# A change to a kernel

A Trainium2 kernel in Tile for eight cores. Each change is traced through the code before it is run; then its result is given, and at the end why.

## The inputs

From the reference program:

~~~python
kernel_name = 'mk_macaron_d1_jaxref_r8_8e3625'
~~~

The reference program's inputs, by name, type and shape, before any split over the cores:

~~~text
L0_attn_hidden_states: bfloat16 [8, 256, 128]
L0_attn_Wq: bfloat16 [128, 128]
L0_attn_Wk: bfloat16 [128, 128]
L0_attn_Wv: bfloat16 [128, 128]
L0_attn_Wg: bfloat16 [128, 128]
L0_attn_Wo: bfloat16 [128, 128]
L0_attn_lepe_w: bfloat16 [128, 1, 5]
L0_attn_lepe_b: bfloat16 [128]
L0_ffn_Wr: bfloat16 [128, 8]
L0_ffn_br: bfloat16 [8]
L0_ffn_W1: bfloat16 [8, 128, 512]
L0_ffn_b1: bfloat16 [8, 512]
L0_ffn_W2: bfloat16 [8, 512, 128]
L0_ffn_b2: bfloat16 [8, 128]
~~~

## The kernel

This version passes the check below.

~~~python
import numpy as np
import concourse.bass as bass
import concourse.tile as tile
from concourse import mybir
BF = mybir.dt.bfloat16
F32 = mybir.dt.float32
U32 = mybir.dt.uint32
ALU = mybir.AluOpType
ACTF = mybir.ActivationFunctionType
AX = mybir.AxisListType
ET = mybir.EngineType
P = 128
S = 256
E = 8
EPS = 1e-5
def input_shard_spec():
    return {"L0_attn_hidden_states": (("core_a", "core_b", "hbm"), None, None)}
def _tables():
    import ml_dtypes
    ident = np.eye(P, dtype=np.float32)
    rt = np.zeros((P, P), np.float32)
    for h in range(8):
        for j in range(8):
            rt[h * 16 + 8 + j, h * 16 + j] = -1.0
            rt[h * 16 + j, h * 16 + 8 + j] = 1.0
    inv = 1.0 / 10000.0 ** (np.arange(0, 16, 2, dtype=np.float32) / 16)
    fr = np.arange(S, dtype=np.float32)[:, None] * inv[None, :]
    emb = np.concatenate([fr, fr], axis=-1)
    cos, sin = np.cos(emb), np.sin(emb)
    cosT = np.tile(cos.T, (8, 1)) * 0.25
    sinT = np.tile(sin.T, (8, 1)) * 0.25
    tk = np.stack([cos, sin], axis=1).reshape(2, P, 32).transpose(1, 0, 2)
    tf = np.stack([cos[:, :8], sin[:, :8]], axis=1).reshape(P, 2, 16)
    head = np.arange(P) // 16
    mask = (head[:, None] == head[None, :]).astype(np.float32)
    mask8 = (head[:, None] == np.arange(8)[None, :]).astype(np.float32)
    sel8 = ((np.arange(P) % 8)[:, None] == (np.arange(16) % 8)[None, :]).astype(np.float32)
    iota8 = np.tile(np.arange(8, dtype=np.float32), (P, 1))
    sub = ident.copy()
    sub[P - 1, :] = -1.0
    sub[P - 1, P - 1] = 0.0
    cb = np.concatenate([sub, ident, rt, tk.reshape(P, 64), mask], axis=1)
    quad = (np.arange(P)[:, None] // 32 == np.arange(4)[None, :]).astype(np.float32)
    cf = np.concatenate([iota8, quad, ident, tf.reshape(P, 32), mask8, sel8, cosT, sinT], axis=1)
    return np.ascontiguousarray(cb.astype(ml_dtypes.bfloat16)), np.ascontiguousarray(cf.astype(np.float32))
def kernel(tc: tile.TileContext, ins: dict, outs: list) -> None:
    nc = tc.nc
    x_d = ins["L0_attn_hidden_states"]
    out = outs[0]
    cb_np, cf_np = _tables()
    cb_d = nc.inline_tensor(cb_np, name="cb")
    cf_d = nc.inline_tensor(cf_np, name="cf")
    with (
        tc.sbuf_pool(name="w", bufs=1) as wp,
        tc.sbuf_pool(name="a", bufs=1) as ap,
        tc.sbuf_pool(name="h", bufs=8) as hp,
        tc.psum_pool(name="ph", bufs=4) as php,
        tc.psum_pool(name="py", bufs=2) as pyp,
        tc.psum_pool(name="pm", bufs=1) as pmp,
        tc.psum_pool(name="pj", bufs=1) as pjp,
        tc.manual_schedule(engines={ET.PE, ET.DVE, ET.Activation, ET.SP, ET.Pool}),
    ):
        x = ap.tile([P, 2, P], BF, name="x")
        nc.sync.dma_start(out=x[:], in_=x_d[:, :, :].rearrange("o (p t) d -> p (o t) d", t=2))
        zt = wp.tile([P, 512], BF, name="zt")
        nc.vector.memset(zt[:], 0.0)
        b2 = wp.tile([P, P], BF, name="b2")
        nc.gpsimd.memset(b2[:], 0.0)
        cb = wp.tile([P, cb_np.shape[1]], BF, name="cb")
        cf = wp.tile([P, cf_np.shape[1]], F32, name="cf")
        sub = cb[:, 0:128]
        ident = cb[:, 128:256]
        irt = cb[:, 128:384]
        tok_t = cb[:, 384:448]
        mask = cb[:, 448:576]
        iota8 = cf[:, 0:8]
        quad = cf[:, 8:12]
        ident32 = cf[:, 12:140]
        tokf = cf[:, 140:172]
        mask8 = cf[:, 172:180]
        sel16 = cf[:, 180:196]
        trigT = cf[:, 196:708].rearrange("p (a s) -> p a s", a=2)
        W1r = wp.tile([P, E, 512], BF, name="W1r")
        W1b = wp.tile([P, E, 512], BF, name="W1b")
        W1 = wp.tile([P, E, 512], BF, name="W1")
        W2 = wp.tile([P, E, 4, P], BF, name="W2")
        w1_d = ins["L0_ffn_W1"]
        w2_d = ins["L0_ffn_W2"]
        wr_d = ins["L0_ffn_Wr"]
        Wrr = wp.tile([P, E], BF, name="Wrr")
        Wrb = wp.tile([P, E], BF, name="Wrb")
        Wrh = wp.tile([P, E], BF, name="Wrh")
        Wrl = wp.tile([P, E], BF, name="Wrl")
        Wraw = wp.tile([P, 5, P], BF, name="Wraw")
        lw = wp.tile([P, 5], BF, name="lw")
        lb = wp.tile([P, 1], BF, name="lb")
        nc.vector.memset(Wrb[:], 0.0)
        nc.scalar.dma_start(out=cb[:, 0:256], in_=cb_d[:, 0:256])
        nc.gpsimd.dma_start(out=Wrr[0 : P - 1, :], in_=wr_d[0 : P - 1, :])
        nc.gpsimd.dma_start(out=Wrr[P - 1 : P, :], in_=ins["L0_ffn_br"][:].rearrange("(o e) -> o e", o=1))
        nc.gpsimd.dma_start(out=Wrb[0 : P - 1, :], in_=wr_d[P - 1 : P, :].to_broadcast([P - 1, E]))
        nc.gpsimd.dma_start(
            out=W1[P - 1 : P, :, :], in_=ins["L0_ffn_b1"][:, :].rearrange("(o e) h -> o e h", o=1)
        )
        for i in range(4):
            nc.gpsimd.dma_start(out=b2[32 * i : 32 * i + E, :], in_=ins["L0_ffn_b2"][:, :])
        nc.gpsimd.dma_start(out=lw[:], in_=ins["L0_attn_lepe_w"][:, :, :].rearrange("c o k -> c (o k)"))
        nc.gpsimd.dma_start(out=lb[:], in_=ins["L0_attn_lepe_b"][:].rearrange("(c o) -> c o", o=1))
        def ld1(e):
            nc.sync.dma_start(out=W1r[:, e, :], in_=w1_d[e, :, :])
            if e not in (1, 3):
                nc.sync.dma_start(out=W1b[:, e, :], in_=w1_d[e, P - 1 : P, :].to_broadcast([P, 512]))
        def ld2(e):
            nc.sync.dma_start(out=W2[:, e, :, :], in_=w2_d[e, :, :].rearrange("(p c) d -> p c d", c=4))
        ld1(0)
        ld1(1)
        ld2(0)
        nc.sync.dma_start(out=cf[:, 0:12], in_=cf_d[:, 0:12])
        ld1(2)
        ld1(3)
        ld2(1)
        ld1(4)
        ld1(5)
        ld2(2)
        ld1(6)
        ld2(3)
        ld1(7)
        for e in range(4, E):
            ld2(e)
        nc.sync.dma_start(out=cb[:, 256:], in_=cb_d[:, 256:])
        nc.sync.dma_start(out=cf[:, 12:196], in_=cf_d[:, 12:196])
        for i, n in ((1, "Wk"), (2, "Wv"), (3, "Wg"), (0, "Wq"), (4, "Wo")):
            nc.sync.dma_start(out=Wraw[:, i, :], in_=ins["L0_attn_" + n][:, :])
        nc.sync.dma_start(out=cf[:, 196:], in_=cf_d[:, 196:])
        ones = wp.tile([P, P], BF, name="ones")
        nc.gpsimd.memset(ones[:], 1.0)
        ctok = wp.tile([P, 8], BF, name="ctok")
        nc.gpsimd.memset(ctok[:], float(S) / P)
        xn1 = ap.tile([P, 2, P], BF, name="xn1")
        xn3 = ap.tile([P, 2, P], BF, name="xn3")
        nc.vector.memset(xn1[:, :, P - 1 :], 1.0)
        nc.gpsimd.memset(xn3[:, :, P - 1 :], 1.0)
        aT = ap.tile([P, S + 4], BF, name="aT")
        nc.gpsimd.memset(aT[:, 0:2], 0.0)
        nc.gpsimd.memset(aT[:, 2 + S :], 0.0)
        junk = pjp.tile([P, 512], F32, name="junk")
        def warm(n, w=512):
            for _ in range(n):
                nc.tensor.matmul(junk[:, 0:w], lhsT=zt[:, 0:P], rhs=zt[:, 0:w], start=True, stop=True)
        def sub_w1(e):
            nc.vector.tensor_tensor(
                out=W1[0 : P - 1, e, :], in0=W1r[0 : P - 1, e, :], in1=W1b[0 : P - 1, e, :], op=ALU.subtract
            )
        half = ap.tile([P, 2], F32, name="half")
        nc.gpsimd.memset(half[:], -0.5)
        class LN:
            def __init__(self, nm, src, dst, width):
                self.src, self.dst, self.w = src, dst, width
                self.st = ap.tile([P, 2, 6], F32, name=nm + "st")
                self.mv = ap.tile([P, 2, 2], F32, name=nm + "mv")
                self.sd = ap.tile([P, 2], F32, name=nm + "sd")
                self.rs = ap.tile([P, 2], F32, name=nm + "rs")
            def stats(self, t):
                nc.vector.bn_stats(self.st[:, t, :], self.src[t])
            def aggr(self, t):
                nc.vector.bn_aggr(self.mv[:, t, :], self.st[:, t, :])
            def sqrt(self, t0, t1):
                nc.scalar.activation(self.sd[:, t0:t1], self.mv[:, t0:t1, 1], ACTF.Sqrt, bias=EPS)
            def rsqrt(self, t0, t1):
                nc.gpsimd.tensor_scalar(self.sd[:, t0:t1], self.mv[:, t0:t1, 1], EPS, None, op0=ALU.add)
                nc.gpsimd.tensor_tensor(
                    out=self.rs[:, t0:t1], in0=self.sd[:, t0:t1], in1=half[:, t0:t1], op=ALU.pow
                )
            def center(self, t, xc):
                nc.vector.tensor_scalar(
                    xc[:, 0 : self.w], self.src[t][:, 0 : self.w], self.mv[:, t, 0:1], None, op0=ALU.subtract
                )
            def scale(self, t, xc):
                nc.vector.tensor_scalar(
                    self.dst[:, t, 0 : self.w], xc[:, 0 : self.w], self.rs[:, t : t + 1], None, op0=ALU.mult
                )
            def recip(self, t0, t1):
                nc.vector.reciprocal(self.rs[:, t0:t1], self.sd[:, t0:t1])
            def norm(self, t):
                nc.vector.tensor_scalar(
                    self.dst[:, t, 0 : self.w], self.src[t][:, 0 : self.w],
                    self.mv[:, t, 0:1], self.rs[:, t : t + 1], op0=ALU.subtract, op1=ALU.mult,
                )
        class Router:
            def __init__(self, nm, xT):
                self.xT = xT
                mk = lambda s, n, d=F32: ap.tile(s, d, name=nm + n)
                self.mx = mk([P, 2, E], "mx")
                self.ix = mk([P, 2, E], "ix", U32)
                self.th = mk([P, 2, E], "th")
                self.om = mk([P, 2, E + 1], "om")
                nc.gpsimd.memset(self.om[:, :, E:], -2.0 * E)
                self.eq = mk([P, 2, E], "eq")
                self.sm = mk([P, 2], "sm")
                self.ixf = mk([P, 2], "ixf")
                self.gate = mk([P, 2, E], "gate")
                self.gb = mk([P, 2, 32], "gb", BF)
                self.g4 = mk([P, 2, 32], "g4", BF)
                self.gT = mk([P, 2, P], "gT", BF)
                nc.gpsimd.memset(self.gb[:], 0.0)
            def logits(self, ts):
                pool, name = {1: (pmp, "pm"), 0: (pyp, "py")}[ts[0]] if len(ts) == 1 else (pjp, "junk")
                self.pl = pool.tile([P, 2, E], F32, name=name)
                for t in ts:
                    sl = self.xT[:, t * P : (t + 1) * P]
                    nc.tensor.matmul(self.pl[:, t, :], lhsT=sl, rhs=Wrh[:], start=True, stop=False)
                    nc.tensor.matmul(self.pl[:, t, :], lhsT=sl, rhs=Wrl[:], start=False, stop=True)
            def steps(self, ts, joint):
                r = slice(ts[0], ts[-1] + 1)
                n = len(ts)
                om, th, pl, sm, eq = self.om, self.th, self.pl, self.sm, self.eq
                bc = lambda v: v.rearrange("p (t o) -> p t o", o=1).to_broadcast([P, n, E])
                def top():
                    for t in ts:
                        nc.vector.max(self.mx[:, t, :], pl[:, t, :])
                    if joint:
                        for t in ts:
                            nc.vector.max_index(self.ix[:, t, :], self.mx[:, t, :], pl[:, t, :])
                        nc.vector.tensor_tensor(out=th[:, r, :], in0=pl[:, r, :], in1=bc(self.mx[:, r, 0]), op=ALU.subtract)
                def index():
                    if not joint:
                        for t in ts:
                            nc.vector.max_index(self.ix[:, t, :], self.mx[:, t, :], pl[:, t, :])
                def tanh():
                    if joint:
                        nc.scalar.activation(th[:, r, :], th[:, r, :], ACTF.Tanh, scale=-1.0)
                    else:
                        for t in ts:
                            nc.scalar.activation(
                                th[:, t, :], pl[:, t, :], ACTF.Tanh, bias=self.mx[:, t, 0:1], scale=-1.0
                            )
                def ixf():
                    nc.vector.tensor_copy(self.ixf[:, r], self.ix[:, r, 0])
                def equal():
                    nc.vector.tensor_tensor(
                        out=eq[:, r, :], in0=iota8.rearrange("p (o e) -> p o e", o=1).to_broadcast([P, n, E]),
                        in1=bc(self.ixf[:, r]), op=ALU.is_equal,
                    )
                def gates():
                    for dst in (self.gate[:, r, :], self.gb[:, r, 0:E]):
                        nc.vector.tensor_tensor(out=dst, in0=eq[:, r, :], in1=bc(sm[:, r]), op=ALU.mult)
                return [
                    top,
                    tanh,
                    index,
                    ixf,
                    equal,
                    lambda: nc.vector.tensor_scalar(om[:, r, 0:E], th[:, r, :], 0.25, 0.25, op0=ALU.mult, op1=ALU.add),
                    lambda: nc.vector.reciprocal(om[:, r, 0:E], om[:, r, 0:E]),
                    lambda: nc.vector.tensor_reduce(sm[:, r], om[:, r, :], axis=AX.X, op=ALU.add),
                    lambda: nc.vector.reciprocal(sm[:, r], sm[:, r]),
                    gates,
                ]
            def gT_dve(self, ts=(0, 1)):
                r = slice(ts[0], ts[-1] + 1)
                nc.vector.transpose(
                    self.g4[:, r, :].rearrange("p t r -> p (t r)"), self.gb[:, r, :].rearrange("p t r -> p (t r)")
                )
            def gT_pool(self, ts=(0, 1)):
                r, n = slice(ts[0], ts[-1] + 1), len(ts)
                nc.gpsimd.tensor_tensor(
                    out=self.gT[:, r, :].rearrange("p t (i r) -> p t i r", i=4),
                    in0=self.g4[:, r, :].rearrange("p t (o r) -> p t o r", o=1).to_broadcast([P, n, 4, 32]),
                    in1=quad.rearrange("p (o i u) -> p o i u", o=1, u=1).to_broadcast([P, n, 4, 32]),
                    op=ALU.mult,
                )
            def b2_pe(self, ts, pool=pmp, name="pm"):
                self.pbb = pool.tile([P, 2, P], F32, name=name)
                for t in ts:
                    nc.tensor.matmul(self.pbb[:, t, :], lhsT=self.gT[:, t, :], rhs=b2[:], start=True, stop=True)
            def b2_add(self, acc, ts):
                a, b = ts[0], ts[-1] + 1
                nc.vector.tensor_tensor(out=acc[:, a:b, :], in0=self.pbb[:, a:b, :], in1=acc[:, a:b, :], op=ALU.add)
        xT1 = ap.tile([P, S], BF, name="xT1")
        xT3 = ap.tile([P, S], BF, name="xT3")
        r1 = Router("r1", xT1)
        r3 = Router("r3", xT3)
        x1 = ap.tile([P, 2, P], F32, name="x1")
        ln1 = LN("l1", [x[:, 0, :], x[:, 1, :]], xn1, P - 1)
        warm(7)
        ln1.stats(0)
        ln1.stats(1)
        ln1.aggr(0)
        ln1.sqrt(0, 1)
        ln1.aggr(1)
        ln1.sqrt(1, 2)
        ln1.recip(0, 1)
        ln1.recip(1, 2)
        ln1.norm(0)
        ln1.norm(1)
        sub_w1(0)
        pt = [pyp.tile([P, P], BF, name="py") for t in range(2)]
        for t in range(2):
            nc.tensor.transpose(pt[t][:], xn1[:, t, :], ident)
        ps1 = php.tile([P, 512], F32, name="ph")
        nc.tensor.matmul(ps1[:], lhsT=sub, rhs=W1r[:, 1, :], start=True, stop=True)
        nc.scalar.activation(zt[0:1, 0:1], zt[0:1, 0:1], ACTF.Gelu)
        nc.scalar.copy(W1[0 : P - 1, 1, :], ps1[0 : P - 1, :])
        wr32 = wp.tile([P, E], F32, name="wr32")
        for t in range(2):
            nc.vector.tensor_copy(xT1[:, t * P : (t + 1) * P], pt[t][:])
        nc.vector.tensor_tensor(out=wr32[:], in0=Wrr[:], in1=Wrb[:], op=ALU.subtract)
        nc.vector.tensor_scalar(Wrh[:], wr32[:], 0.5, None, op0=ALU.mult)
        nc.vector.scalar_tensor_tensor(Wrl[:], wr32[:], 0.5, Wrh[:], op0=ALU.mult, op1=ALU.subtract)
        hs = {}
        def up1(e, halves=(0, 1)):
            if 0 in halves:
                hs[e] = hp.tile([P, 4, S], BF, name="h1")
            h = hs[e]
            for hf in halves:
                ph = php.tile([P, 2, S], F32, name="ph")
                for c in range(2):
                    nc.tensor.matmul(
                        ph[:, c, :], lhsT=W1[:, e, 2 * hf + c :: 4], rhs=xT1[:], start=True, stop=True
                    )
                nc.scalar.activation(h[:, 2 * hf : 2 * hf + 2, :], ph[:], ACTF.Gelu)
        def down1(e):
            h = hs.pop(e)
            if e % 2:
                py = [pjp.tile([P, P], F32, name="junk"), pmp.tile([P, P], F32, name="pm")]
            else:
                py = [pyp.tile([P, P], F32, name="py") for t in range(2)]
            for t in range(2):
                for c in range(4):
                    nc.tensor.matmul(
                        py[t][:], lhsT=h[:, c, t * P : (t + 1) * P], rhs=W2[:, e, c, :],
                        start=(c == 0), stop=(c == 3),
                    )
            return py
        def comb1(e, py, ts=(0, 1)):
            for t in ts:
                nc.vector.scalar_tensor_tensor(
                    x1[:, t, :], py[t][:], r1.gate[:, t, e : e + 1], (x if e == 0 else x1)[:, t, :],
                    op0=ALU.mult, op1=ALU.add,
                )
        diag = wp.tile([P, 5, P], BF, name="diag")
        W4 = wp.tile([P, 4, P], BF, name="W4")
        Wqo = wp.tile([P, 4, P], BF, name="Wqo")
        Wl = wp.tile([P, 4, P], BF, name="Wl")
        Wk32 = wp.tile([P, 2, P], F32, name="Wk32")
        up1(0)
        r1.logits((0, 1))
        st = r1.steps((0, 1), True)
        st[0]()
        st[1]()
        sub_w1(2)
        up1(1)
        st[2]()
        st[3]()
        ps3 = php.tile([P, 512], F32, name="ph")
        nc.tensor.matmul(ps3[:], lhsT=sub, rhs=W1r[:, 3, :], start=True, stop=True)
        def copy_w3(hf):
            part = lambda ap: ap.rearrange("p (k c) -> p k c", c=4)[:, :, 2 * hf : 2 * hf + 2]
            nc.vector.tensor_copy(part(W1[0 : P - 1, 3, :]), part(ps3[0 : P - 1, :]))
        py0 = down1(0)
        up1(2)
        st[5]()
        st[4]()
        st[6]()
        copy_w3(0)
        st[7]()
        copy_w3(1)
        st[8]()
        sub_w1(4)
        st[9]()
        up1(3, (0,))
        py1 = down1(1)
        up1(3, (1,))
        up1(4)
        sub_w1(5)
        r1.gT_dve()
        r1.gT_pool()
        for j in range(5):
            nc.gpsimd.tensor_tensor(
                out=diag[:, j, :], in0=ident, in1=lw[:, j : j + 1].to_broadcast([P, P]), op=ALU.mult
            )
        comb1(0, py0)
        comb1(1, py1)
        pick = wp.tile([P, 2, 2, P], F32, name="pick")
        nc.gpsimd.memset(pick[:], 0.0)
        for a in range(2):
            nc.gpsimd.tensor_copy(pick[:, :, a, a::2], ident32.rearrange("p (t j) -> p t j", t=2))
        sub_w1(6)
        up1(5, (0,))
        py2 = down1(2)
        up1(5, (1,))
        r1.b2_pe((0, 1), php, "ph")
        r1.b2_add(x1, (0, 1))
        sub_w1(7)
        comb1(2, py2)
        py3 = down1(3)
        up1(6)
        up1(7)
        comb1(3, py3)
        for e in range(4, E):
            py = down1(e)
            if e < E - 1:
                comb1(e, py)
        pwa = php.tile([P, 4, P], F32, name="ph")
        nc.tensor.matmul(pwa[:, 0:2, :], lhsT=Wraw[:, 1, :], rhs=irt, start=True, stop=True)
        nc.tensor.matmul(pwa[:, 2, :], lhsT=Wraw[:, 2, :], rhs=ident, start=True, stop=True)
        nc.tensor.matmul(pwa[:, 3, :], lhsT=Wraw[:, 3, :], rhs=ident, start=True, stop=True)
        pwc = php.tile([P, 4, P], F32, name="ph")
        nc.tensor.matmul(pwc[:], lhsT=Wraw[:, 2, :], rhs=diag[:, 0:4, :], start=True, stop=True)
        pwb = php.tile([P, 4, P], F32, name="ph")
        nc.tensor.matmul(pwb[:, 0:2, :], lhsT=Wraw[:, 0, :], rhs=irt, start=True, stop=True)
        nc.tensor.matmul(pwb[:, 2, :], lhsT=Wraw[:, 4, :], rhs=ident, start=True, stop=True)
        nc.tensor.matmul(pwb[:, 3, :], lhsT=Wraw[:, 2, :], rhs=diag[:, 4, :], start=True, stop=True)
        xa = ap.tile([P, 2, P], F32, name="xa")
        ln2 = LN("l2", [x1[:, 0, :], x1[:, 1, :]], xa, P)
        comb1(E - 1, py, (0,))
        comb1(E - 1, py, (1,))
        ln2.stats(0)
        ln2.stats(1)
        ln2.aggr(0)
        ln2.sqrt(0, 1)
        ln2.aggr(1)
        ln2.sqrt(1, 2)
        ln2.recip(0, 1)
        ln2.recip(1, 2)
        ln2.norm(0)
        ln2.norm(1)
        nc.scalar.copy(W4[:], pwa[:])
        nc.scalar.copy(Wqo[:], pwb[:])
        pwo = [pjp.tile([P, P], F32, name="junk"), pmp.tile([P, P], F32, name="pm")]
        def resid(t):
            for a in range(2):
                nc.tensor.matmul(pwo[t][:], lhsT=pick[:, t, a, :], rhs=x1[:, a, :], start=(a == 0), stop=False)
        resid(0)
        resid(1)
        pts = [php.tile([P, P], F32, name="ph"), pyp.tile([P, P], F32, name="py")]
        pCK = pyp.tile([P, 32], F32, name="py")
        pC = pCK[:, 0:16].rearrange("p (a j) -> p a j", a=2)
        for t in range(2):
            nc.tensor.transpose(pts[t][:], xa[:, t, :], ident32)
        for t in range(2):
            nc.tensor.matmul(
                pCK[:, 0:16], lhsT=xa[:, t, :], rhs=tokf[:, t * 16 : t * 16 + 16], start=(t == 0), stop=(t == 1)
            )
        aTf = aT[:, 2 : 2 + S]
        aL = ap.tile([P, S], BF, name="aL")
        Cs = ap.tile([P, 2, 2, 8], BF, name="Cs")
        km = ap.tile([P, 2, 2, P], BF, name="km")
        vv = ap.tile([P, 2, P], BF, name="vv")
        kvb = ap.tile([P, P], BF, name="kvb")
        qm32 = ap.tile([P, 2, 2, P], F32, name="qm32")
        qmb = ap.tile([P, 2, 2, P], BF, name="qmb")
        qml = ap.tile([P, 2, 2, P], BF, name="qml")
        ks = ap.tile([P, 1], F32, name="ks")
        kj = ap.tile([P, 16], F32, name="kj")
        ksh = ap.tile([P, 8], BF, name="ksh")
        ksl = ap.tile([P, 8], BF, name="ksl")
        gS = ap.tile([P, S], BF, name="gS")
        lgT = ap.tile([P, S], BF, name="lgT")
        rec = ap.tile([P, 2, 8], F32, name="rec")
        ot = ap.tile([P, 2, P], BF, name="ot")
        oT = ap.tile([P, 2, P], BF, name="oT")
        tok = [slice(t * P, (t + 1) * P) for t in range(2)]
        nc.vector.tensor_copy(Wl[:], pwc[:])
        for t in range(2):
            nc.scalar.copy(aTf[:, t::2], pts[t][:])
            nc.vector.tensor_tensor(out=aL[:, t::2], in0=pts[t][:], in1=aTf[:, t::2], op=ALU.subtract)
        pk = []
        k32 = ap.tile([P, 2, P], F32, name="k32")
        def kproj(t):
            pkt = php.tile([P, 2, P], F32, name="ph")
            nc.tensor.matmul(pkt[:], lhsT=aTf[:, tok[t]], rhs=W4[:, 0:2, :], start=True, stop=True)
            pk.append(pkt)
        def kmul(t):
            if t:
                nc.scalar.copy(k32[:], pk[t][:])
            (nc.vector, nc.gpsimd)[t].tensor_tensor(
                out=km[:, t, :, :].rearrange("p a (h d) -> p a h d", h=8),
                in0=(pk[0], k32)[t][:].rearrange("p a (h d) -> p a h d", h=8),
                in1=tok_t[:, t * 32 : t * 32 + 32].rearrange("p (a o d) -> p a o d", a=2, o=1)
                .to_broadcast([P, 2, 8, 16]),
                op=ALU.mult,
            )
        pv = pyp.tile([P, 2, P], F32, name="py")
        pqs = []
        def qproj(t):
            pq = php.tile([P, 2, P], F32, name="ph")
            pqs.append(pq)
            for a in range(2):
                nc.tensor.matmul(pq[:, a, :], lhsT=Wqo[:, a, :], rhs=aTf[:, tok[t]], start=True, stop=False)
                nc.tensor.matmul(pq[:, a, :], lhsT=Wqo[:, a, :], rhs=aL[:, tok[t]], start=False, stop=True)
        def qmul(t):
            nc.vector.tensor_tensor(out=qm32[:, t, :, :], in0=pqs[t][:], in1=trigT[:, :, tok[t]], op=ALU.mult)
        kproj(0)
        kproj(1)
        nc.scalar.copy(Cs[:, :, 0, :], pC)
        kmul(0)
        kmul(1)
        nc.vector.tensor_tensor(out=Cs[:, :, 1, :], in0=pC, in1=Cs[:, :, 0, :], op=ALU.subtract)
        qproj(0)
        for u in range(2):
            nc.tensor.matmul(pv[:, u, :], lhsT=aTf[:, tok[u]], rhs=W4[:, 2, :], start=True, stop=True)
        qproj(1)
        for a in range(2):
            nc.tensor.matmul(pCK[:, 16:32], lhsT=W4[:, a, :], rhs=Cs[:, a, :, :], start=(a == 0), stop=(a == 1))
        qmul(0)
        nc.vector.scalar_tensor_tensor(
            kj[:], pCK[:, 16:32], 1.0, sel16, op0=ALU.mult, op1=ALU.mult, accum_out=ks[:]
        )
        nc.scalar.copy(vv[:], pv[:])
        qmul(1)
        nc.vector.tensor_scalar(ksh[:], mask8, ks[:], None, op0=ALU.mult)
        for t in range(2):
            nc.scalar.copy(qmb[:, t, :, :], qm32[:, t, :, :])
        pg = php.tile([P, S], F32, name="ph")
        nc.tensor.matmul(pg[:], lhsT=W4[:, 3, :], rhs=aTf, start=True, stop=True)
        nc.scalar.copy(gS[:], pg[:])
        pl = php.tile([P, S], F32, name="ph")
        pn = [php.tile([P, P], F32, name="ph") for t in range(2)]
        pkv = pyp.tile([P, P], F32, name="py")
        def lepe(j):
            lhsT = Wl[:, j, :] if j < 4 else Wqo[:, 3, :]
            nc.tensor.matmul(pl[:], lhsT=lhsT, rhs=aT[:, j : j + S], start=(j == 0), stop=(j == 4))
        def vsum(t):
            for u in range(2):
                nc.tensor.matmul(pn[t][:], lhsT=ones[:], rhs=vv[:, u, :], start=(u == 0), stop=False)
        def kv(t):
            for a in range(2):
                nc.tensor.matmul(
                    pkv[:], lhsT=km[:, t, a, :], rhs=vv[:, t, :], start=(t + a == 0), stop=(t + a == 2)
                )
        lepe(0)
        lepe(1)
        kv(0)
        vsum(0)
        kv(1)
        lepe(2)
        lepe(3)
        lepe(4)
        nc.vector.tensor_tensor(out=qml[:, 0, :, :], in0=qm32[:, 0, :, :], in1=qmb[:, 0, :, :], op=ALU.subtract)
        nc.vector.scalar_tensor_tensor(ksl[:], mask8, ks[:], ksh[:], op0=ALU.mult, op1=ALU.subtract)
        nc.vector.tensor_tensor(out=kvb[:], in0=pkv[:], in1=mask, op=ALU.mult)
        nc.gpsimd.tensor_tensor(out=qml[:, 1, :, :], in0=qm32[:, 1, :, :], in1=qmb[:, 1, :, :], op=ALU.subtract)
        pd = [pyp.tile([P, 8], F32, name="py"), php.tile([P, 8], F32, name="ph")]
        def num(t):
            for a in range(2):
                nc.tensor.matmul(pn[t][:], lhsT=qmb[:, t, a, :], rhs=kvb[:], start=False, stop=(a == 1))
        def den(t):
            nc.tensor.matmul(pd[t][:], lhsT=ones[:], rhs=ctok[:], start=True, stop=False)
            for q, k in ((qmb, ksh), (qmb, ksl), (qml, ksh)):
                for a in range(2):
                    nc.tensor.matmul(
                        pd[t][:], lhsT=q[:, t, a, :], rhs=k[:], start=False, stop=(q is qml and a == 1)
                    )
        leb = ap.tile([P, S], BF, name="leb")
        nc.scalar.activation(leb[:], pl[:], ACTF.Identity, bias=lb[:])
        for t in range(2):
            nc.gpsimd.tensor_tensor(out=lgT[:, tok[t]], in0=leb[:, tok[t]], in1=gS[:, tok[t]], op=ALU.mult)
        x2 = ap.tile([P, 2, P], F32, name="x2")
        den(0)
        num(0)
        vsum(1)
        den(1)
        num(1)
        po = [pyp.tile([P, P], BF, name="py"), pyp.tile([P, P], BF, name="py")]
        ln3 = LN("l3", [p[:] for p in pwo], xn3, P - 1)
        def recip(t):
            nc.vector.reciprocal(rec[:, t, :], pd[t][:])
        def over(t):
            nc.vector.tensor_tensor(
                out=ot[:, t, :].rearrange("p (h d) -> p h d", h=8),
                in0=pn[t][:].rearrange("p (h d) -> p h d", h=8),
                in1=rec[:, t, :].rearrange("p (h o) -> p h o", o=1).to_broadcast([P, 8, 16]),
                op=ALU.mult,
            )
        def turn(t):
            nc.tensor.transpose(po[t][:], ot[:, t, :], ident)
            nc.vector.tensor_tensor(out=oT[:, t, :], in0=po[t][:], in1=gS[:, tok[t]], op=ALU.mult)
        def project(t):
            nc.tensor.matmul(pwo[t][:], lhsT=oT[:, t, :], rhs=Wqo[:, 2, :], start=False, stop=True)
        def gated_lepe(t):
            nc.tensor.matmul(pwo[t][:], lhsT=lgT[:, tok[t]], rhs=Wqo[:, 2, :], start=False, stop=False)
        recip(0)
        over(0)
        recip(1)
        over(1)
        turn(0)
        gated_lepe(0)
        turn(1)
        gated_lepe(1)
        project(0)
        project(1)
        junk = php.tile([P, 512], F32, name="ph")
        warm(4)
        xc3 = [ap.tile([P, P], F32, name=f"xc3{t}") for t in range(2)]
        ln3.stats(0)
        ln3.aggr(0)
        ln3.sqrt(0, 1)
        ln3.center(0, xc3[0])
        ln3.recip(0, 1)
        ln3.scale(0, xc3[0])
        ln3.stats(1)
        ln3.aggr(1)
        ln3.rsqrt(1, 2)
        x3 = ap.tile([P, 2, P], F32, name="x3")
        x3b = ap.tile([P, 2, P], F32, name="x3b")
        x3c = ap.tile([P, P], F32, name="x3c")
        pt0 = pyp.tile([P, P], BF, name="py")
        nc.tensor.transpose(pt0[:], xn3[:, 0, :], ident)
        nc.vector.tensor_copy(xT3[:, 0:P], pt0[:])
        ln3.center(1, xc3[1])
        nc.scalar.activation(zt[0:1, 0:1], zt[0:1, 0:1], ACTF.Gelu)
        for t in range(2):
            nc.scalar.copy(x2[:, t, :], pwo[t][:])
        hs2 = {}
        def up2(u):
            t, e = divmod(u, E)
            h = hp.tile([P, 4, P], BF, name="h2")
            ph = php.tile([P, 4, P], F32, name="ph")
            for c in range(4):
                nc.tensor.matmul(
                    ph[:, c, :], lhsT=W1[:, e, c::4], rhs=xT3[:, t * P : (t + 1) * P], start=True, stop=True
                )
            hs2[u] = h, ph
            if u != 1:
                up2_act(u)
        def up2_act(u):
            h, ph = hs2[u]
            nc.scalar.activation(h[:], ph[:], ACTF.Gelu)
        def down2(u):
            t, e = divmod(u, E)
            h, _ = hs2.pop(u)
            if u >= 11 and u % 4 == 3:
                py = pmp.tile([P, P], F32, name="pm")
            elif u == 2 or (u >= 5 and u % 4 == 1):
                py = pjp.tile([P, P], F32, name="junk")
            else:
                py = pyp.tile([P, P], F32, name="py")
            for c in range(4):
                nc.tensor.matmul(py[:], lhsT=h[:, c, :], rhs=W2[:, e, c, :], start=(c == 0), stop=(c == 3))
            return py
        mine = [ap.tile([P, P], BF, name=f"mine{t}") for t in range(2)]
        every0 = ap.tile([64, 8, 2 * P], BF, name="every0")
        every1 = [ap.tile([32, 8, 2 * P], BF, name=f"every1{h}") for h in range(2)]
        def comb2(u, py):
            t, e = divmod(u, E)
            g = r3.gate[:, t, e : e + 1]
            if e == 1:
                nc.vector.tensor_scalar(x3b[:, t, :], py[:], g, None, op0=ALU.mult)
                return
            acc = x3b if e % 2 == 1 else x3
            nc.vector.scalar_tensor_tensor(
                x3c[:] if u == 2 * E - 1 else acc[:, t, :], py[:], g, (x2 if e == 0 else acc)[:, t, :], op0=ALU.mult, op1=ALU.add
            )
        def join(t, out):
            nc.vector.tensor_tensor(out=out, in0=x3[:, t, :], in1=x3c[:] if t else x3b[:, t, :], op=ALU.add)
        def store(t, h, every, q):
            n = 2 * every.shape[0]
            lo = t * P + h * n
            q.dma_start(
                out=out[:, lo : lo + n, :].rearrange("r (p a) d -> p r (a d)", a=2), in_=every[:]
            )
        def bcast(cc, every, src, sem):
            return cc.remote_dma_broadcast_einops(
                every[:], src, remote_sem=sem, repeat="R (p a) f -> S p R (a f)", sizes={"a": 2}
            )
        def send(t):
            if t == 0:
                with tc.collective(replica_groups=[list(range(8))], shared_outs=[every0[:]], sems=1) as cc:
                    (recv,) = cc.sems
                    inc = bcast(cc, every0, mine[0][:], recv)
                    cc.wait_inc(recv, inc, acquire=[every0[:]])
                store(0, 0, every0, nc.sync)
                return
            with tc.collective(replica_groups=[list(range(8))], shared_outs=[e[:] for e in every1], sems=2) as cc:
                incs = [bcast(cc, every1[h], mine[1][h * 64 : h * 64 + 64, :], cc.sems[h]) for h in range(2)]
                for h in range(2):
                    cc.wait_inc(cc.sems[h], incs[h], acquire=[every1[h][:]])
            for h in range(2):
                store(1, h, every1[h], nc.sync)
        up2(0)
        r3.logits((0,))
        s0 = r3.steps((0,), False)
        up2(1)
        s0[0]()
        s0[2]()
        s0[1]()
        up2_act(1)
        ln3.scale(1, xc3[1])
        s0[3]()
        up2(2)
        up2(3)
        pt1 = pyp.tile([P, P], BF, name="py")
        nc.tensor.transpose(pt1[:], xn3[:, 1, :], ident)
        s0[5]()
        s0[4]()
        ups = {u: (u + 4,) for u in range(3, 8)} | {8: (12, 13), 9: (14,), 10: (15,)}
        s0[6]()
        nc.vector.tensor_copy(xT3[:, P:], pt1[:])
        s0[7]()
        s0[8]()
        s0[9]()
        pys = []
        for u in range(3):
            pys.append(down2(u))
            up2(u + 4)
            if u == 0:
                r3.logits((1,))
                s1 = r3.steps((1,), False)
                s1[0]()
                s1[2]()
                s1[1]()
        comb2(0, pys[0])
        r3.gT_dve((0,))
        r3.gT_pool((0,))
        s1[3]()
        comb2(1, pys[1])
        comb2(2, pys[2])
        s1[5]()
        s1[4]()
        s1[6]()
        for u in range(3, 2 * E):
            py = down2(u)
            for n in ups.get(u, ()):
                up2(n)
            if u == 6:
                r3.b2_pe((0,))
            if u == 9:
                r3.b2_pe((1,))
            comb2(u, py)
            if u == 3:
                s1[7]()
            if u == 4:
                s1[8]()
                s1[9]()
            if u == 5:
                r3.gT_dve((1,))
                r3.gT_pool((1,))
            if u == 9:
                r3.b2_add(x2, (1,))
            if u == 7:
                r3.b2_add(x3, (0,))
                join(0, mine[0][:])
                send(0)
        join(1, mine[1][:])
        send(1)
~~~

## The check

Each version is built for the chip and then run in the instruction-level simulator with its race detector on. The run must end, and the outputs must be finite and agree with the reference within bounds. A version can fail by a data race, a semaphore race, a deadlock, NaN or inf, wrong values, a read of memory that it has not written, or a refusal by the build. The simulator fills memory that was never written with NaN and refuses most reads of bytes that still belong to an earlier tile. Tile gives a tile its slot at its first write; tiles of one tag take their slots in the order in which the code first writes them, while other ready work may be reordered; a deadlock over slots is found when the kernel is built. The race detector takes semaphore waits and drains, with what follows from them, as order. Queue order serves between TensorE's matmuls and transposes, except in the row-tile case below; on another engine it does not order a compute instruction's write after an earlier compute instruction's read, whatever the distance. It also counts as data races, when nothing orders them, two engines on one PSUM bank and 32-partition quadrant, reads included; two matmuls from different row tiles of one tiling mode into one bank and quadrant; and two Pool instructions in which different Q7 cores both read or both write the same 16 partitions, the cores being counted from each operand's start partition. A wait on an engine's compute instruction covers its earlier compute instructions. Most reads of SBUF or PSUM bytes last written under another tensor's name are refused, padding included.

## Change 1, to the kernel above

~~~diff
--- before.py
+++ after.py
@@ -187,8 +187,8 @@
                     self.mv[:, t, 0:1], self.rs[:, t : t + 1], op0=ALU.subtract, op1=ALU.mult,
                 )
         class Router:
-            def __init__(self, nm, xT):
-                self.xT = xT
+            def __init__(self, nm, xT, eng):
+                self.xT, self.eng = xT, eng
                 mk = lambda s, n, d=F32: ap.tile(s, d, name=nm + n)
                 self.mx = mk([P, 2, E], "mx")
                 self.ix = mk([P, 2, E], "ix", U32)
@@ -235,15 +235,15 @@
                                 th[:, t, :], pl[:, t, :], ACTF.Tanh, bias=self.mx[:, t, 0:1], scale=-1.0
                             )
                 def ixf():
-                    nc.vector.tensor_copy(self.ixf[:, r], self.ix[:, r, 0])
+                    self.eng.tensor_copy(self.ixf[:, r], self.ix[:, r, 0])
                 def equal():
-                    nc.vector.tensor_tensor(
+                    self.eng.tensor_tensor(
                         out=eq[:, r, :], in0=iota8.rearrange("p (o e) -> p o e", o=1).to_broadcast([P, n, E]),
                         in1=bc(self.ixf[:, r]), op=ALU.is_equal,
                     )
                 def gates():
                     for dst in (self.gate[:, r, :], self.gb[:, r, 0:E]):
-                        nc.vector.tensor_tensor(out=dst, in0=eq[:, r, :], in1=bc(sm[:, r]), op=ALU.mult)
+                        self.eng.tensor_tensor(out=dst, in0=eq[:, r, :], in1=bc(sm[:, r]), op=ALU.mult)
                 return [
                     top,
                     tanh,
@@ -278,8 +278,8 @@
                 nc.vector.tensor_tensor(out=acc[:, a:b, :], in0=self.pbb[:, a:b, :], in1=acc[:, a:b, :], op=ALU.add)
         xT1 = ap.tile([P, S], BF, name="xT1")
         xT3 = ap.tile([P, S], BF, name="xT3")
-        r1 = Router("r1", xT1)
-        r3 = Router("r3", xT3)
+        r1 = Router("r1", xT1, nc.gpsimd)
+        r3 = Router("r3", xT3, nc.vector)
         x1 = ap.tile([P, 2, P], F32, name="x1")
         ln1 = LN("l1", [x[:, 0, :], x[:, 1, :]], xn1, P - 1)
         warm(7)
~~~

### Trace

1. The diff, hunk by hunk.
 - Hunk 1: `Router.__init__` takes `eng` and stores `self.eng`. No tile is added or resized.
 - Hunk 2: `ixf()`, `equal()` and `gates()` issue on `self.eng`. They touch `ixf` [P,2] F32, `ix` [P,2,8] U32, `eq` [P,2,8] F32, `iota8` = `cf[:, 0:8]`, `sm` [P,2] F32, `gate` [P,2,8] F32 and `gb` [P,2,32] BF. All come from `ap` or `wp`, both SBUF.
 - Hunk 3: `r1` gets `nc.gpsimd` and `r3` gets `nc.vector`. So r3 issues exactly what it did before, and only r1's four instructions move from VectorE to Pool: one copy, one compare, two multiplies.
 - No PSUM bank, no hand-written semaphore, pool tag or slice changes.

2. Constructor calls. `Router(` is called twice, and both calls now pass three arguments. `self.eng` is set before any method uses it, and the nested functions read `self` from the enclosing `steps`. Closed: the names resolve.

3. Operand memories. GpSimd cannot reach PSUM, as the Trainium skill's PSUM page states. Does any moved instruction touch `pl`, the `junk` PSUM tile? `ixf` reads `self.ix`; `equal` reads `iota8` and `self.ixf`; `gates` reads `eq` and `sm` and writes `gate` and `gb`. The readers of r1's `pl` are in `top` (`nc.vector.max`, `max_index`, the subtract), and those stay on VectorE. `tanh` in joint mode reads `th`, SBUF. Closed: no moved operand is PSUM.

4. Operand shapes with ts = (0, 1): r = 0:2, n = 2. `ix[:, 0:2, 0]` is [128, 2] with step 8, into `ixf[:, 0:2]`. `iota8` broadcasts to [128,2,8] with a zero step on the second dim; `bc(ixf)` is [128,2,8] with a zero step on the last. `eq` is [128,2,8]. `gates` writes `gate[:, 0:2, :]` [128,2,8] and `gb[:, 0:2, 0:8]` [128,2,8] inside rows of 32. Every operand starts at partition 0 and covers 128 partitions through dim 0. The zero steps have the same form as Pool's `gT_pool`, which broadcasts both inputs and writes BF. Closed for shape.

5. Op legality on Pool. `tensor_copy` U32 to F32, `is_equal` on F32, `mult` F32 with F32 or BF output. The Trainium skill lists `tensor_copy` as a common GPSIMD operation and describes `TENSOR_TENSOR` there, with the ordinary elementwise path computing in fp32. It does not list every ALU op allowed. The printed code already runs `ALU.pow`, `ALU.mult` and `ALU.subtract` through `nc.gpsimd.tensor_tensor`; that does not itself prove `is_equal`. No printed line or rule refuses the compare, so a small uncertainty remains rather than a finding.

6. Values. `ix` holds 0 to 7; the conversion to F32 is exact. `iota8` holds 0.0 to 7.0, so the compare gives exactly one 1.0 per token. The multiply by `sm` keeps one value and zeros the rest; rounding to BF for `gb` is the same conversion kind as before. Does moving engines change which expert wins? The index is still made by VectorE's `max_index`. Closed: same numbers.

7. Order into Pool. Producers: `max_index` inside `st[0]` (joint branch) writes `ix` for t = 0 and t = 1, both at entry 0 of each eight read, so the bytes `ix[:, 0:2, 0]` are written. `iota8` comes from `nc.sync.dma_start(out=cf[:, 0:12], ...)`. `sm` comes from `st[7]` and `st[8]` on VectorE. Are these crossings waited for? Tile records every access of a tile and generates the semaphores; `manual_schedule` sets the order and nothing here is in a `tile_critical`. Pool thus waits on VectorE's `max_index`, on the DMA, and on VectorE's reciprocal. Closed.

8. Order inside Pool. `ixf` to `equal` to `gates` is a chain on one engine. Cores start the next instruction independently, so could a core read stale data? Core k serves partitions 16k to 16k+15 of every operand, and all operands start at 0, so each core reads only what it wrote; also Tile tracks these RAW edges. The detector's case of two cores writing or reading the same 16 partitions needs different start partitions; none differ. `gates` overwrites `gb[:, :, 0:8]` after `nc.gpsimd.memset(self.gb[:], 0.0)`, a write after a write on Pool, tracked too, and same cores again. Columns 8 to 31 keep the zeros. Closed.

9. Order out of Pool. `gT_dve` on VectorE reads all of `gb`; it previously needed a wait on Pool for the memset, and now also on `gates`. `comb1(e, ...)` reads `r1.gate[:, t, e:e+1]` as a VectorE pointer scalar, now produced by Pool. Both are recorded RAW edges. Is any of `eq`, `gate`, `gb` rewritten later? r1's steps run once and r3 has its own `r3...` tiles. So there is no WAR edge across engines. Closed.

10. Deadlock. Pool queue order: opening memsets and DMAs, Router memsets, then `ixf` (at `st[3]`), `equal` (`st[4]`), `gates` (`st[9]`), `gT_pool`, five `diag` multiplies, the `pick` work. VectorE: `st[0]`, `sub_w1(2)`, `st[5]`, `st[6]`, `copy_w3(0)`, `st[7]`, `copy_w3(1)`, `st[8]`, `sub_w1(4)`, `sub_w1(5)`, `gT_dve`, `comb1(0)`.
 `equal` on Pool waits for VectorE's `st[0]` only. `gates` waits for `st[8]`, which depends on `om` (Pool memset made earlier) and not on Pool's `eq`. `gT_dve` waits for `gates`; `gT_pool` waits for `gT_dve`. Could Pool's queue hold something before `gates` that waits on a VectorE instruction after `gT_dve`? Apart from `ixf` and `equal`, everything before is initial memsets and loads: `Wrb` DMA waits on VectorE's memset at the very start. No such entry. Every edge points backwards in program order.

11. Slots. The held PSUM tiles `py0` and `py1` (tags `py`, `junk`, `pm`) wait for `comb1`, which waits for `gate`. `py1` takes `junk` after r1's logits `pl`, whose readers are all in `st[0]`; `tanh` does not read it. TensorE reaches `down1(2)` needing `py` slots: two slots, used by `py0`, freed by `comb1(0)`, which precedes on VectorE and waits only on Pool's `gates`. No cycle. `junk` release no longer relates to the moved instructions, which never read it. Closed.

12. Port sharing. VectorE and Pool contend for the shared SBUF port pair; the Trainium skill describes blocking for the instruction's length, not a wrong result. The longer path delays `gT_dve`, `comb1` and what follows them. Closed as timing.

13. Weighing. No race, cycle, unwritten read or value change follows from the lines. The riskiest new access is VectorE's read of `r1.gate` and `gb` written by Pool, closed by Tile's RAW tracking and by `st[9]` preceding `gT_dve` in the code. The residual risk is a build refusal of `is_equal` or the U32 copy on Pool, which nothing supports. The forecast is a pass.

Verdict before the run: it passes the check (chance of passing: 88 in 100).

### Result

The version was refused by the build.

~~~text
AssertionError: tensor_tensor on nc.gpsimd: is_equal with in0 dt.float32, in1 dt.float32 and out dt.float32 has no Pool-engine datapath: with a floating-point out the Pool engine runs only pow, or add, subtract and mult on floating-point inputs (neuron-cc: NCC_IBIR766 "the Pool engine only supports pow/add/subtract/mult for float TensorTensor", or NCC_IXCG966 / NCC_IXCG083 when in0 is a 32- or 64-bit integer); use nc.vector.tensor_tensor
~~~

## Trying a fix

The message refuses a `tensor_tensor` on `nc.gpsimd` with `is_equal`, in0, in1 and out all float32: with a floating-point out, Pool runs only pow, add, subtract and mult. The only `is_equal` in the kernel stands in `equal()`, with `iota8` and `bc(self.ixf[:, r])` as inputs and `eq` as output, all F32. Change 1 made that line `self.eng.tensor_tensor(`, and `r1` passes `nc.gpsimd`, so `st[4]()` asks Pool for the compare. Step 5 left this doubt open without deciding it. The repair has to give the compare an engine that runs it, and the message names `nc.vector.tensor_tensor`. The two `gates()` products are float `mult`, which Pool runs, so they and the `ixf` copy can stay on `self.eng`.

~~~diff
--- before.py
+++ after.py
@@ -238,5 +238,5 @@
                     self.eng.tensor_copy(self.ixf[:, r], self.ix[:, r, 0])
                 def equal():
-                    self.eng.tensor_tensor(
+                    nc.vector.tensor_tensor(
                         out=eq[:, r, :], in0=iota8.rearrange("p (o e) -> p o e", o=1).to_broadcast([P, n, E]),
                         in1=bc(self.ixf[:, r]), op=ALU.is_equal,
~~~

The compare returns to VectorE, where the passing kernel had it, so the refusal goes. New crossings are Pool's `ixf` to VectorE's `equal`, and `eq` back to Pool's `gates()`; both are tile accesses that Tile makes wait, and every edge points backwards in program order, so no cycle forms. No tile or slot changes. The remaining risk is a refusal that the first hid, of the U32 to F32 `tensor_copy` on Pool, which nothing printed forbids. Chance of passing: 90 in 100.

The patched version passed the check.

The run confirms that the compare was the only thing the build refused and that the `ixf` copy and both `gates()` products pass on Pool; the patched version was not run on a chip. The patch cures the fault. It gives up one of the four moved instructions, and `r1`'s chain now crosses from Pool to VectorE and back, which its data require. No other printed line needs mending.

## Why change 1 failed

The deciding rule comes from the build's message: the operation and the dtypes together decide whether Pool can run a `tensor_tensor`, and a compare of floats is not among its operations. Before the change these lines were protected by standing on `nc.vector`, for both routers. The build refused this version, so there is no program and nothing reaches a chip.

The trace in hindsight. Step 5 went wrong in its weighing. It says "No printed line or rule refuses the compare, so a small uncertainty remains rather than a finding". That let the lack of a listed restriction stand almost as permission, though the step had noted that `ALU.pow` on Pool does not prove `is_equal`.

The printed hint is narrow: the `tensor_tensor` calls on `nc.gpsimd` use only `pow`, `mult` and `subtract`, while the one `is_equal` stood on VectorE. That was reason to give the open point more weight, though not proof.

Two smaller claims are off. Step 11 says that `comb1(0)` "waits only on Pool's `gates`", but it also reads `py0`, which TensorE writes in `down1(0)`. Step 10 says that `equal` waits "for VectorE's `st[0]` only", but it also reads `iota8`, loaded by the sync DMA of `cf[:, 0:12]`. Neither bears on the refusal.

The memory and shape checks of steps 3 and 4 hold. Step 13 names the compare and the U32 copy together as the residual risk; the copy passed in the patched version.

To carry over. When a VectorE `tensor_tensor` is moved to `nc.gpsimd`, check its ALU op with its input and output dtypes against what Pool runs as a `tensor_tensor`: with a floating-point output only pow, or add, subtract and mult on floating-point inputs, so a `tensor_tensor` compare such as `is_equal` stays on VectorE.
